# A change to a kernel

A Trainium2 kernel in raw Bass for eight cores. Each change is traced through the code before it is run; then its result is given, and at the end why.

## The inputs

The reference program's inputs, by name, type and shape, before any split over the cores:

~~~text
x: float32 [8, 64, 256, 4]
x_txt: int32 [8, 77]
L0_tok_Wq_w: float32 [64, 64]
L0_tok_Wq_b: float32 [64]
L0_tok_Wk_w: float32 [64, 64]
L0_tok_Wk_b: float32 [64]
L0_tok_Wv_w: float32 [64, 64]
L0_tok_Wv_b: float32 [64]
L0_tok_w_bias: float32 [256, 256]
L0_tok_out_w: float32 [256, 256]
L0_tok_out_b: float32 [256]
L0_tok_ln_g: float32 [256]
L0_tok_ln_b: float32 [256]
L0_tok_local_mask: bool [256, 256]
L0_txt_emb_table: float32 [50257, 64]
L0_txt_conv_w: float32 [3, 64, 64]
L0_txt_conv_b: float32 [64]
L0_txt_spos0: float32 [64, 64]
L0_txt_spos1: float32 [64, 64]
L0_attn_q_proj_weight: float32 [256, 256]
L0_attn_k_proj_weight: float32 [256, 256]
L0_attn_v_proj_weight: float32 [256, 256]
L0_attn_o_proj_weight: float32 [256, 256]
L0_ffn_w_gate: int32 [768, 256]
L0_ffn_w_up: int32 [768, 256]
L0_ffn_w_down: int32 [256, 768]
~~~

## The kernel

This version passes the check below. Parts that the changes do not touch are left out, as marked.

~~~python
from contextlib import ExitStack
import numpy as np
import concourse.bass as bass
from concourse import mybir
CORES = 8
F, L, H4 = 64, 256, 4
MODEL = H4 * F
T = 77
S = L + T
HEADS, HD = 16, 16
HIDDEN = 768
P = 128
CH = MODEL // P
HC = HIDDEN // P
TILES = [(0, P), (P, P), (2 * P, T)]
QT = S // 3
QTE = QT + QT % 2
QW = [S, S - P, T]
QOFF = [0, S, 2 * S - P]
PW = sum(QW)
SB = -(-S // 32)
# ... lines 22 to 28 stand in the diff
BIG = 256.0
BY_TENSOR = (0, 1, 3, 5)
FIRST = {1: [("W", 0, 0), ("W", 0, 1), ("W", 1, 0), ("W", 1, 1)], 6: [("F", 2, 0)], 7: [("V", 1, 0)]}
BETWEEN = {1: [("Q", 3, 0)], 2: [("Q", 5, 0)],
           3: [("W", 2, 0)], 5: [("V", 0, 1), ("V", 0, 2)], 7: [("V", 1, 1), ("V", 1, 2)]}
AFTER = {1: [("K", 3, 0)], 2: [("K", 5, 0)], 3: [("W", 2, 1)], 4: [("V", 0, 0)]}
def _step(i):
    units = [("T", i - 2, 0)] if i >= 2 else []
    units += [("M", i, 1)] + FIRST.get(i, []) + [("X", i - 1, 0)]
    if i >= 2:
        units += [("T", i - 2, 1)]
# ... lines 40 to 46 left out
UNITS += [("T", 6, 0), ("X", 7, 0), ("T", 6, 1), ("V", 2, 0), ("T", 7, 0), ("V", 2, 1), ("T", 7, 1), ("V", 2, 2),
# ... lines 48 to 56 left out
def read_out(unit):
    kind, pr, f = unit
    return {"P": ("low_ready", 2 * pr + 2), "M": ("row_max", 2 * pr + f + 1),
            "T": ("exp_done", 3 * pr + 2 * f + 1)}[kind]
FFN_ORDER = (2, 0, 1)
def build(nc, x_mix, x_flat, tokens, pos, wkvq, wbt, maskt, outw, rows3,
          emb, convw, spos, wqkv_t, wo_t, select, shift_rows, wgu, wd, out):
    f32, bf16, f16 = mybir.dt.float32, mybir.dt.bfloat16, mybir.dt.float16
    i32, u8 = mybir.dt.int32, mybir.dt.uint8
    ALU, ACT, AX = mybir.AluOpType, mybir.ActivationFunctionType, mybir.AxisListType
    ctx = ExitStack()
    with ctx:
        def sb(name, shape, dt=f32):
            return ctx.enter_context(nc.sbuf_tensor(name, shape, dt))
        ident = sb("ident", [P, P])
# ... lines 72 to 77 left out
        resid = sb("resid", [P, 3, MODEL])
        tok_sb = sb("tok_sb", [T, 1], i32)
        pos_sb = sb("pos_sb", [T, F])
        emb_sb = sb("emb_sb", [T, F])
        conv_sb = sb("conv_sb", [F + 1, 3, F])
        spos_sb = sb("spos_sb", [P, F])
        xcT = sb("xcT", [F + 1, T + 2])
        selx = sb("selx", [T, 2, F])
        smx = sb("smx", [T, 2])
# ... lines 87 to 93 stand in the diff
        wb_sb = sb("wb_sb", [P, 2, L])
        mask_sb = sb("mask_sb", [P, 2, L], u8)
        wbm = sb("wbm", [P, 2, L])
        ew = sb("ew", [P, 2, L])
        outw_sb = sb("outw_sb", [P, CH, MODEL])
        rows_sb = sb("rows_sb", [P, 3, MODEL])
        ekv = sb("ekv", [P, 2, 2, MODEL])
        tq = sb("tq", [P, CH, L])
        sg = sb("sg", [P, CH, L])
        rden = sb("rden", [P, CH, L])
        gd = sb("gd", [P, CH, L])
        yT = sb("yT", [P, CH, L])
        hg = sb("hg", [P, 2, MODEL])
        st_m, mv_m, ve_m, rs_m = sb("st_m", [P, 2, 6]), sb("mv_m", [P, 2, 2]), sb("ve_m", [P, 2]), sb("rs_m", [P, 2])
        st_a, mv_a, ve_a, rs_a = sb("st_a", [P, 3, 6]), sb("mv_a", [P, 3, 2]), sb("ve_a", [P, 3]), sb("rs_a", [P, 3])
        st_f, mv_f, ve_f, rs_f = sb("st_f", [P, 3, 6]), sb("mv_f", [P, 3, 2]), sb("ve_f", [P, 3]), sb("rs_f", [P, 3])
        wqkv_sb = sb("wqkv_sb", [P, 3, CH, MODEL])
        wo_sb = sb("wo_sb", [P, 2, MODEL])
        sel_sb = sb("sel_sb", [P, 4, 4, P], f16)
        shift_sb = sb("shift_sb", [P, 1])
        xln = sb("xln", [P, 3, MODEL])
        xlnT = sb("xlnT", [P, CH, S])
        q_hi, q_lo, k_hi, k_lo = (sb(n, [P, CH, S], f16) for n in ("q_hi", "q_lo", "k_hi", "k_lo"))
# ... lines 117 to 125 left out
        scale = sb("scale", [P, SB * 32])
        oh = sb("oh", [P, GROUPS, S])
        xlnf = sb("xlnf", [P, 3, MODEL])
        xfh = sb("xfh", [P, CH, S], f16)
        xfl = sb("xfl", [P, CH, S], f16)
# ... lines 131 to 135 left out
        ost = sb("ost", [P, 3, MODEL])
        wgu_sb = sb("wgu_sb", [P, 2, CH, HIDDEN], f16)
        wd_sb = sb("wd_sb", [P, HC, MODEL], f16)
        ones = nc.const_aps.tensor(1.0, [P, 512], bf16)
        PAIRS = [ctx.enter_context(nc.psum_tensor(f"banks{i}", [P, 1024], f32)) for i in range(4)]
        bank = [PAIRS[i // 2][:, 512 * (i % 2):512 * (i % 2) + 512] for i in range(8)]
        VALUES = (bank[0][:, 0:MODEL], bank[1][:, 0:MODEL], bank[7][:, 0:MODEL])
        RES = (bank[2][:, 0:MODEL], bank[5][:, 0:MODEL], bank[6][:, 0:MODEL])
        def stack_bank(u):
            return {0: bank[2:4], 1: bank[4:6]}.get(u[1], (bank[7], bank[7]))["QK".index(u[0])]
        WV = (bank[7], bank[7], bank[3], bank[4])
        MAXIMA = bank[6][:, 0:3 * QTE // 2].bitcast(f16)
        XFT = (bank[7], bank[4], bank[3])
        LAST = (slice(0, P), slice(P, S))
        LAST_HEADS = (slice(2 * P, S), slice(0, 2 * P))
# ... lines 151 to 161 stand in the diff
        mt_tr shifted st_mm exp_done selected pv_mm norm_steps normed joined oproj_mm resid_kept
        ffn_bn ffn_aggr ffn_eps ffn_rstd ffn_applied fxt_tr
        fx_hi fx_lo gate_mm up_mm tanh_done a_ready h_ready h_hi h_lo h_last h_hi_last h_lo_last
        down_mm final_ready out_stored""".split()
        names += [f"stacks_{pr}" for pr in range(HPAIRS) if pr not in BY_TENSOR]
        s = {n: ctx.enter_context(nc.semaphore(n)) for n in names}
        block = ctx.enter_context(nc.Block())
        @block.sync
# ... lines 170 to 186 stand in the diff
            sp.wait_ge(s["stack_consts"], 1)
            for pr in range(HPAIRS):
                if pr in BY_TENSOR:
                    continue
                c, row = pr // 4, 2 * HD * (pr % 4)
                for halved, parts in (("high_ready", ((QS, q_hi, (0, 1)), (KS, k_hi, (0, 2)))),
                                      ("low_ready", ((QS, q_lo, (2,)), (KS, k_lo, (1,))))):
                    for qk, (stack, src, slots) in enumerate(parts):
                        sp.wait_ge(s[halved], 2 * c + qk + 1)
                        for slot in slots:
                            sp.dma_start(stack[slot:P:4, pr, 0:S], src[row:row + 2 * HD, c, :]) \
                                .then_inc(s[f"stacks_{pr}"], 16)
            sp.wait_ge(s["final_ready"], 2)
            sp.dma_start(out[0:2 * P, :].rearrange("(t p) m -> p t m", t=2), ost[:, 0:2, :]) \
                .then_inc(s["out_stored"], 16)
            sp.wait_ge(s["final_ready"], 3)
            sp.dma_start(out[2 * P:S, :], ost[0:T, 2, :]).then_inc(s["out_stored"], 16)
            sp.wait_ge(s["out_stored"], 32)
# ... lines 205 to 211 stand in the diff
            g.memset(ident_h[:, :], 0.0).then_inc(s["consts_ready"], 1)
            pool.wait_ge(s["consts_ready"], 4)
            for m in (ident, identb, ident_h):
                g.affine_select(out=m[:, :], in_=m[:, :], compare_op=ALU.not_equal, fill=1.0, base=0,
                                pattern=[[-1, P]], channel_multiplier=1).then_inc(s["consts_ready"], 1)
            g.affine_select(out=causal[:, :], in_=causal[:, :], compare_op=ALU.is_ge, fill=MASKED, base=0,
                            pattern=[[-1, QT]], channel_multiplier=1).then_inc(s["consts_ready"], 1)
            pool.wait_ge(s["loaded_tok"], 16)
            g.indirect_dma_start(emb_sb[:, :], None, emb, bass.IndirectOffsetOnAxis(tok_sb[:, 0:1], 0)) \
                .then_inc(s["gathered"], 16)
            g.memset(nhalf[:, :], -0.5)
            g.memset(half[:, :], 0.5).then_inc(s["consts_ready"], 1)
            g.memset(V[:, :, :, :], 0.0).then_inc(s["zeros_ready"], 1)
            pool.wait_ge(s["zeros_ready"], 1)
# ... lines 226 to 252 stand in the diff
                    pool.wait_ge(s["mt_tr"], pr - 1)
                m = mx[0:QT, pr, :, :]
                hi, lo = (mhl[0:QT, pr % 2, :, :].rearrange("p t (e w) -> p t e w", e=2)[:, :, :, 3 + 4 * n]
                          for n in range(2))
                g.tensor_scalar(hi, m, -1.0 / BIG, None, ALU.mult).then_inc(s["maxima_ready"], 1)
                pool.wait_ge(s["maxima_ready"], 3 * pr + 1)
                g.tensor_scalar(mbig[0:QT, :, :], hi, BIG, None, ALU.mult).then_inc(s["maxima_ready"], 1)
                pool.wait_ge(s["maxima_ready"], 3 * pr + 2)
                g.tensor_tensor(lo, m, mbig[0:QT, :, :], ALU.add).then_inc(s["maxima_ready"], 1)
            for u in UNITS:
# ... lines 263 to 265 left out
                if kind != "T":
                    continue
                for kt in ((0,), (1, 2))[f]:
                    rows = TILES[kt][1]
                    pool.wait_ge(s["exp_done"], 3 * pr + kt + 1)
                    blk = probs[0:rows, pr, :, QOFF[kt]:QOFF[kt] + rows]
                    g.affine_select(out=blk, in_=blk, compare_op=ALU.is_ge, fill=0.0, base=0,
                                    pattern=[[0, 2], [1, rows]], channel_multiplier=-1).then_inc(s["selected"], 1)
            for n, t in enumerate(FFN_ORDER):
                inverse_root("ffn", t, n + 1, ve_f, rs_f)
            for c in range(HC - 1):
                pool.wait_ge(s["h_hi"], c + 1)
                g.tensor_tensor(hTl[:, c, :], hh[:, c % 2, :], hTh[:, c, :], ALU.subtract).then_inc(s["h_lo"], 1)
# ... lines 279 to 292 stand in the diff
            act.wait_ge(s["consts_ready"], 9)
# ... lines 294 to 315 stand in the diff
                a.copy(xlnT[:, :, t0:t0 + rows], XT[n][:, 0:CH * P].rearrange("p (c w) -> p c w", c=CH)[:, :, 0:rows]) \
                    .then_inc(s["xt_copied"], 1)
            def high_halves(pr):
                for qk, dst in enumerate((q_hi, k_hi)):
                    act.wait_ge(s["qk_mm"], 2 * pr + qk + 1)
                    a.copy(dst[:, pr, :], PAIRS[(0, 3)[pr]][:, 512 * qk:512 * qk + S]).then_inc(s["high_ready"], 1)
            def query_stack(pr, src):
                act.wait_ge(s["stack_mm"], 2 * BY_TENSOR.index(pr) + 1)
                a.copy(QS[:, pr, 0:S], src[:, 0:S]).then_inc(s["stacked"], 1)
            def key_stack(pr, src):
                act.wait_ge(s["stack_mm"], 2 * BY_TENSOR.index(pr) + 2)
                a.activation(KS[:, pr, 0:S], src[:, 0:S], ACT.Identity, bias=shift_sb[:, 0:1]).then_inc(s["stacked"], 1)
            def value_copies(t):
                act.wait_ge(s["v_mm"], t + 1)
                rows = TILES[t][1]
                for b in range(2):
                    last = a.copy(V[0:rows, t, :, :].rearrange("p (c b j) w -> p c b j w", b=2, j=4)
# ... lines 333 to 337 left out
            for u in UNITS:
# ... lines 339 to 347 left out
                elif kind == "T":
                    pair = PAIRS[place(u)]
                    act.wait_ge(s["st_mm"], 2 * pr + f + 1)
                    for kt in ((0,), (1, 2))[f]:
                        rows, off = TILES[kt][1], (0, 0, QW[1])[kt]
                        a.activation(probs[0:rows, pr, :, QOFF[kt]:QOFF[kt] + QW[kt]],
                                     pair[0:rows, :].rearrange("p (e w) -> p e w", e=2)[:, :, off:off + QW[kt]],
                                     ACT.Exp, scale=HD ** -0.5).then_inc(s["exp_done"], 1)
            for n, t in enumerate(FFN_ORDER):
                t0, rows = TILES[t]
                act.wait_ge(s["fxt_tr"], n + 1)
                a.copy(xfh[:, :, t0:t0 + rows], XFT[n][:, 0:CH * P].rearrange("p (c w) -> p c w", c=CH)[:, :, 0:rows]) \
                    .then_inc(s["fx_hi"], 1)
            act.wait_ge(s["ffn_applied"], len(TILES))
            for t, (_, rows) in enumerate(TILES):
                a.copy(resid[0:rows, t, :], RES[t][0:rows, :]).then_inc(s["resid_kept"], 1)
            for c in range(HC + 1):
                if c < HC:
# ... lines 366 to 368 left out
                    a.activation(tg[:, c % 2, :], GATE_UP[c % 2][0][:, 0:S], ACT.Tanh, scale=0.5 / 127.0) \
                        .then_inc(s["tanh_done"], 1)
                if 0 < c < HC:
                    act.wait_ge(s["h_ready"], c)
                    a.copy(hTh[:, c - 1, :], hh[:, (c - 1) % 2, :]).then_inc(s["h_hi"], 1)
            for n, r in enumerate(LAST):
                act.wait_ge(s["h_last"], n + 1)
                a.copy(hTh[:, HC - 1, r], hh[:, (HC - 1) % 2, r]).then_inc(s["h_hi_last"], 1)
# ... lines 377 to 389 stand in the diff
                v.tensor_tensor(ekv[:, t, 0, :].rearrange("p (h d) -> p h d", h=H4),
                                ekv[:, t, 1, :].rearrange("p (h d) -> p h d", h=H4),
# ... lines 392 to 428 stand in the diff
                def sums(self, t, src):
                    rows = TILES[t][1]
                    v.bn_stats(self.st[0:rows, t, :], src).then_inc(s[self.name + "_bn"], 1)
                def moments(self, t, count):
                    rows = TILES[t][1]
                    dve.wait_ge(s[self.name + "_bn"], count)
                    v.bn_aggr(self.mv[0:rows, t, :], self.st[0:rows, t, :]).then_inc(s[self.name + "_aggr"], 1)
                def add_eps(self, t, tiles):
                    rows = TILES[t][1]
                    dve.wait_ge(s[self.name + "_aggr"], tiles)
                    v.tensor_scalar(self.ve[0:rows, t:t + 1], self.mv[0:rows, t, 1:2], EPS, None, ALU.add) \
                        .then_inc(s[self.name + "_eps"], 1)
                def apply(self, t, count, src, dst):
                    rows = TILES[t][1]
                    dve.wait_ge(s[self.name + "_rstd"], count)
                    v.tensor_scalar(dst[0:rows, t, :], src, self.mv[0:rows, t, 0:1], self.rs[0:rows, t:t + 1],
                                    ALU.subtract, ALU.mult).then_inc(s[self.name + "_applied"], 1)
            mix = Norm("mix", st_m, mv_m, ve_m, rs_m)
            att = Norm("att", st_a, mv_a, ve_a, rs_a)
            ffn = Norm("ffn", st_f, mv_f, ve_f, rs_f)
            def mixed(t):
                return bank[1 + t][:, 0:MODEL]
            def gain(t):
                dve.wait_ge(s["mix_aggr"], t + 1)
                v.scalar_tensor_tensor(out=hg[:, t, :], in0=mixed(t), scalar=mv_m[:, t, 0:1], in1=rows_sb[:, 1, :],
                                       op0=ALU.subtract, op1=ALU.mult).then_inc(s["mix_gain"], 1)
            def shift(t):
                dve.wait_ge(s["mix_rstd"], t + 1)
                dve.wait_ge(s["mix_gain"], t + 1)
                v.scalar_tensor_tensor(out=resid[:, t, :], in0=hg[:, t, :], scalar=rs_m[:, t:t + 1],
# ... lines 459 to 490 stand in the diff
            t0, rows = TILES[2]
            dve.wait_ge(s["xt_tr"], 3)
            v.tensor_copy(xlnT[:, :, t0:t0 + rows],
                          XT[2][:, 0:CH * P].rearrange("p (c w) -> p c w", c=CH)[:, :, 0:rows]) \
                .then_inc(s["xt_copied_last"], 1)
            def low_halves(c):
                pair = PAIRS[(0, 3)[c]]
                for qk, (hi, lo) in enumerate(((q_hi, q_lo), (k_hi, k_lo))):
                    dve.wait_ge(s["high_ready"], 2 * c + qk + 1)
                    v.tensor_tensor(lo[:, c, :], pair[:, 512 * qk:512 * qk + S], hi[:, c, :], ALU.subtract) \
                        .then_inc(s["low_ready"], 1)
            def row_max(u, pair):
# ... lines 503 to 505 left out
                for t, off in (((0, 0), (1, QT)), ((2, 0),))[f]:
                    last = v.tensor_reduce(mx[0:QT, pr, t, :], both[:, :, off:off + QT * (t + 1)], axis=AX.X,
                                           op=ALU.max)
                last.then_inc(s["row_max"], 1)
            def shift_queries(pr):
                dve.wait_ge(s["mt_tr"], pr + 1)
                q3 = QS[:, pr, 0:S].rearrange("p (t w) -> p t w", t=3)
                v.tensor_tensor(q3, q3, MAXIMA.rearrange("p (t w) -> p t w", t=3)[:, :, 0:QT], ALU.add) \
# ... lines 514 to 517 left out
            def invert_sums(g):
                dve.wait_ge(s["norm_steps"], 3 * g + 1)
                v.reciprocal(denr[:, g % 2, :, g % 2],
                             denT[:, :].rearrange("p (b c) -> p b c", c=32)[:, :, HD * (1 - g % 2)]) \
                    .then_inc(s["norm_steps"], 1)
            def spread_inverses(g):
                dve.wait_ge(s["norm_steps"], 3 * g + 2)
                v.transpose(scale[:, :], denr[:, g % 2, :, :].unsqueeze(3).to_broadcast([P, SB, 2, HD])) \
                    .then_inc(s["norm_steps"], 1)
            def normalise(g):
                dve.wait_ge(s["norm_steps"], 3 * g + 3)
                for r in (slice(0, S),) if g < GROUPS - 1 else LAST_HEADS:
                    v.tensor_tensor(oh[:, g, r], scale[:, r], WV[g][:, r], ALU.mult).then_inc(s["normed"], 1)
            def join(g, r, count):
                dve.wait_ge(s["normed"], count)
                v.tensor_tensor(oh[:, g, r], oh[:, g, r], oh[:, g + 1, r], ALU.add).then_inc(s["joined"], 1)
            low_halves(0)
            dve.wait_ge(s["stack_mm"], 1)
            v.tensor_copy(QS[:, 0, 0:S], bank[2][:, 0:S]).then_inc(s["first_queries"], 1)
            for u in UNITS:
# ... lines 538 to 554 left out
                elif u == ("X", HPAIRS - 1, 0):
# ... lines 556 to 559 left out
                    join(0, slice(0, S), 2)
# ... lines 561 to 565 left out
            for n, r in enumerate(LAST_HEADS):
# ... lines 567 to 569 left out
            def ffn_sums(t, parts):
                dve.wait_ge(s["oproj_mm"], parts)
                ffn.sums(t, attended(t))
            def low_half(n):
                t0, rows = TILES[FFN_ORDER[n]]
                dve.wait_ge(s["fx_hi"], n + 1)
                v.tensor_tensor(xfl[:, :, t0:t0 + rows],
                                XFT[n][:, 0:CH * P].rearrange("p (c w) -> p c w", c=CH)[:, :, 0:rows],
                                xfh[:, :, t0:t0 + rows], ALU.subtract).then_inc(s["fx_lo"], 1)
            ffn_sums(2, 1)
            ffn.moments(2, 1)
            ffn_sums(0, 2)
            ffn.add_eps(2, 1)
            ffn.moments(0, 2)
            ffn_sums(1, 3)
            ffn.add_eps(0, 2)
            ffn.moments(1, 3)
            ffn.add_eps(1, 3)
            ffn.apply(2, 1, attended(2), xlnf)
            ffn.apply(0, 2, attended(0), xlnf)
            ffn.apply(1, 3, attended(1), xlnf)
# ... lines 591 to 593 left out
            for c in range(HC):
                gate, up = GATE_UP[c % 2]
                dve.wait_ge(s["tanh_done"], c + 1)
                v.scalar_tensor_tensor(out=ag[:, c % 2, :], in0=tg[:, c % 2, :], scalar=1.0, in1=gate[:, 0:S],
                                       op0=ALU.add, op1=ALU.mult).then_inc(s["a_ready"], 1)
# ... lines 599 to 602 left out
                for n, r in enumerate((slice(0, S),) if c < HC - 1 else LAST):
                    v.scalar_tensor_tensor(out=hh[:, c % 2, r], in0=ag[:, c % 2, r], scalar=HSCALE / (2 * 127.0 ** 2),
                                           in1=up[:, r], op0=ALU.mult, op1=ALU.mult) \
                        .then_inc(s["h_ready" if c < HC - 1 else "h_last"], 1)
            for n, r in enumerate(LAST):
                dve.wait_ge(s["h_hi_last"], n + 1)
                v.tensor_tensor(hTl[:, HC - 1, r], hh[:, (HC - 1) % 2, r], hTh[:, HC - 1, r], ALU.subtract) \
                    .then_inc(s["h_lo_last"], 1)
            for t, (_, rows) in enumerate(TILES):
                dve.wait_ge(s["down_mm"], t + 1)
                v.scalar_tensor_tensor(out=ost[0:rows, t, :], in0=DOWN[t][0:rows, 0:MODEL],
                                       scalar=1.0 / (127.0 * HSCALE), in1=resid[0:rows, t, :],
                                       op0=ALU.mult, op1=ALU.add).then_inc(s["final_ready"], 1)
        @block.tensor
        def _(pe):
            mm, tr = nc.tensor.matmul, nc.tensor.transpose
# ... lines 619 to 677 stand in the diff
            keep_warm(bank[4], WARM_NORM[0])
            def project(dst, qk, c, t0, cols):
                for kc in range(CH):
                    last = mm(dst[:, t0:t0 + cols], wqkv_sb[:, qk, kc, P * c:P * c + P], xlnT[:, kc, t0:t0 + cols],
                              start=(kc == 0), stop=(kc == CH - 1))
                return last
            def values(t, kc):
                t0, rows = TILES[t]
                dst = VALUES[t]
                last = mm(dst[0:rows, :], xlnT[:, kc, t0:t0 + rows], wqkv_sb[:, 2, kc, :], start=(kc == 0),
                          stop=(kc == CH - 1), skip_group_check=True)
                if kc == CH - 1:
                    last.then_inc(s["v_mm"], 1)
            pe.wait_ge(s["loaded_qkv"], 16)
            def columns(n):
                pe.wait_ge(s["att_applied"], n + 1)
                rows = TILES[n][1]
                for c in range(CH):
                    last = tr(XT[n][:, P * c:P * c + rows], xln[0:rows, n, P * c:P * c + P], ident[0:rows, 0:rows])
# ... lines 697 to 706 left out
            keep_warm(bank[5], WARM_NORM[1])
# ... lines 708 to 719 left out
            def stack(pr, qk, dst):
# ... lines 721 to 723 left out
                mm(dst[:, 0:S], sel_sb[:, pr % 4, 2 * qk, :], hi[:, c, :], start=True, stop=False)
                pe.wait_ge(s["low_ready"], 2 * c + qk + 1)
                mm(dst[:, 0:S], sel_sb[:, pr % 4, 2 * qk + 1, :], lo[:, c, :], start=False, stop=True) \
                    .then_inc(s["stack_mm"], 1)
            def scores_by_query(u, pair):
# ... lines 729 to 735 left out
                for n, (t, off) in enumerate((((0, 0), (1, QT)), ((2, 0),))[f]):
                    for e in range(2):
                        dst, r = pair[0:QT, 512 * e:512 * e + 512], slice(STK * e, STK * e + STK)
                        mm(dst[:, off:off + QT * (t + 1)], QS[r, pr, QT * t:QT * t + QT], KS[r, pr, 0:QT * (t + 1)],
                           start=(n == 0), stop=False, skip_group_check=True)
                for e in range(2):
                    dst = pair[0:QT, 512 * e:512 * e + S]
                    if f == 0:
                        at = dst.rearrange("p (b w) -> p b w", b=3)[:, 0:3:2, :]
                        mask = causal[0:QT, :].unsqueeze(1).to_broadcast([QT, 2, QT])
                    else:
                        at, mask = dst[:, 2 * QT:S], causal[0:QT, :]
                    last = mm(at, identb[0:QT, 0:QT], mask, start=False, stop=True, skip_group_check=True)
                last.then_inc(s["row_max_mm"], 1)
            def maxima_to_rows(u):
# ... lines 751 to 756 left out
                for t in range(3):
                    last = tr(MAXIMA[:, QTE * t:QTE * t + QT], mhl[0:QT, pr % 2, t, :],
                              ident_h[0:QT, 0:QT])
                last.then_inc(s["mt_tr"], 1)
            def scores_by_key(u, pair):
                _, pr, f = u
                pe.wait_ge(s["shifted"], pr + 1)
                for n, kt in enumerate(((0,), (1, 2))[f]):
                    t0, rows = TILES[kt]
                    for e in range(2):
                        r = slice(STK * e, STK * e + STK)
                        off = 512 * e + (0, 0, QW[1])[kt]
                        last = mm(pair[0:rows, off:off + QW[kt]], KS[r, pr, t0:t0 + rows], QS[r, pr, t0:S],
                                  start=(n == 0), stop=True, skip_group_check=True)
                last.then_inc(s["st_mm"], 1)
            def weighted_values(u):
                _, g, kt = u
                t0, rows = TILES[kt]
                pe.wait_ge(s["selected"], 3 * (2 * g + 1) + kt + 1)
                for j in range(4):
                    last = mm(WV[g][32 * j:32 * j + 32, t0:S], V[0:rows, kt, 4 * g + j, :],
                              probs[0:rows, 2 * g + j // 2, j % 2, QOFF[kt]:QOFF[kt] + QW[kt]],
                              start=(kt == 0), stop=(kt == len(TILES) - 1), skip_group_check=True)
                if kt == len(TILES) - 1:
                    last.then_inc(s["pv_mm"], 1)
            def residual_tokens(f):
                for t in ((0, 1), (2,))[f]:
                    rows = TILES[t][1]
                    mm(RES[t][0:rows, :], ident[0:rows, 0:rows], resid[0:rows, t, :], start=True, stop=False,
                       skip_group_check=True)
            def out_projection(g, f):
                pe.wait_ge(s["joined"], 3 - f if g else 1)
                for t in ((0, 1), (2,))[f]:
                    t0, rows = TILES[t]
                    last = mm(RES[t][0:rows, :], oh[:, g, t0:t0 + rows], wo_sb[:, g // 2, :], start=False,
# ... lines 792 to 797 left out
            for u in UNITS:
# ... lines 799 to 817 left out
                elif kind == "X":
                    maxima_to_rows(u)
                elif kind == "T":
# ... lines 821 to 835 left out
                elif kind == "F":
                    keep_warm(bank[6], pr)
# ... lines 838 to 846 left out
            keep_warm(bank[0], WARM_FFN)
            def ffn_columns(n):
# ... lines 849 to 851 left out
                for c in range(CH):
                    last = tr(XFT[n][:, P * c:P * c + rows], xlnf[0:rows, t, P * c:P * c + P], ident[0:rows, 0:rows])
                last.then_inc(s["fxt_tr"], 1)
            def first_chunk(n, x, halved):
                t0, rows = TILES[FFN_ORDER[n]]
                pe.wait_ge(s[halved], n + 1)
                for gu, done in enumerate(("gate_mm", "up_mm")):
                    for kc in range(CH):
                        last = mm(GATE_UP[0][gu][:, t0:t0 + rows], wgu_sb[:, gu, kc, 0:P], x[:, kc, t0:t0 + rows],
                                  start=(kc == 0 and x is xfh), stop=(kc == CH - 1 and x is xfl), skip_group_check=True)
# ... lines 862 to 864 left out
            keep_warm(bank[0], 1)
            ffn_columns(1)
            pe.wait_ge(s["loaded_ffw"], 32)
# ... lines 868 to 873 left out
            def ffn_product(dst, gu, c, name):
                for kc in range(CH):
                    for x in (xfh, xfl):
                        last = mm(dst[:, 0:S], wgu_sb[:, gu, kc, P * c:P * c + P], x[:, kc, :],
                                  start=(kc == 0 and x is xfh), stop=(kc == CH - 1 and x is xfl))
                last.then_inc(s[name], 1)
            for c in range(1, HC + 3):
# ... lines 881 to 889 left out
                if c >= 3:
                    k = c - 3
                    def down(x, t):
                        t0, rows = TILES[t]
                        return mm(DOWN[t][0:rows, 0:MODEL], x[:, k, t0:t0 + rows], wd_sb[:, k, :],
# ... lines 895 to 907 left out
def kernel(**inputs):
# ... lines 909 to 912 left out
    def halves(w):
        return w.T.reshape(-1, P, w.shape[0]).transpose(1, 0, 2)
    select = np.zeros((4, 2, HD, 4, 4, 2, HD, 4), np.float16)
    pairs, dims = np.arange(4)[:, None], np.arange(HD)[None, :]
    for which, slots in enumerate(((0, 1), (2,), (0, 2), (1,))):
# ... lines 918 to 920 left out
    shift_rows = np.zeros((2, HD, 4, 1), np.float32)
    shift_rows[:, 0, 3] = BIG
    shift_rows[:, 1, 3] = -1.0
    depth = F // 2
    angle = np.arange(T, dtype=np.float32)[:, None] * \
        (np.float32(1.0) / np.float32(2500) ** (np.arange(depth, dtype=np.float32)[None, :] / np.float32(depth)))
    pos = np.concatenate([np.sin(angle), np.cos(angle)], -1).astype(np.float32)
    conv = np.concatenate([x["L0_txt_conv_w"].transpose(1, 0, 2), np.zeros((1, 3, F), np.float32)], 0)
    conv[F, 2, :] = x["L0_txt_conv_b"]
    wo = x["L0_attn_o_proj_weight"].T.reshape(2, 2, 4, HD, MODEL).transpose(2, 1, 3, 0, 4)
    wkvq = np.concatenate([np.concatenate([x[f"L0_tok_W{n}_w"].T, x[f"L0_tok_W{n}_b"][None]], 0) for n in "kvq"], 1)
    shared = dict(
        pos=pos, wkvq=wkvq,
        wbt=halves(x["L0_tok_w_bias"]), maskt=halves(x["L0_tok_local_mask"]),
        outw=x["L0_tok_out_w"].reshape(CH, P, MODEL).transpose(1, 0, 2),
        rows3=np.broadcast_to(np.stack([x["L0_tok_out_b"], x["L0_tok_ln_g"], x["L0_tok_ln_b"]])[None],
                              (P, 3, MODEL)),
        emb=x["L0_txt_emb_table"], convw=conv,
        spos=np.concatenate([x["L0_txt_spos0"], x["L0_txt_spos1"]], 0),
        wqkv_t=np.stack([halves(x[f"L0_attn_{n}_proj_weight"]) for n in "qkv"], 1),
        wo_t=wo.reshape(P, 2, MODEL),
        select=select.reshape(P, 4, 4, P), shift_rows=shift_rows.reshape(P, 1),
        wgu=np.stack([halves(x["L0_ffn_w_gate"]), halves(x["L0_ffn_w_up"])], 1),
        wd=halves(x["L0_ffn_w_down"]),
# ... lines 945 to 951 stand in the diff
    nc = bacc.Bacc("TRN2", target_bir_lowering=False, num_devices=1)
    shared = {n: np.ascontiguousarray(a) for n, a in shared.items()}
    sent = [{f"in_{n}": a for n, a in shared.items()} for _ in range(CORES)]
    for core in range(CORES):
        sent[core].update({f"in_{n}": np.ascontiguousarray(a[core]) for n, a in own.items()})
    args = {}
# ... lines 958 to 960 left out
    args["out"] = nc.dram_tensor("out", (S, MODEL), mb.dt.float32, kind="ExternalOutput").ap()
    build(nc, **args)
    r = run_bass_kernel_spmd(nc, sent, core_ids=list(range(CORES)))
    return np.stack([r.results[core]["out"] for core in range(CORES)])
~~~

## The check

Each version is built for the chip and then run in the instruction-level simulator with its race detector on. The run must end, and the outputs must be finite and agree with the reference within bounds. A version can fail by a data race, a semaphore race, a deadlock, NaN or inf, wrong values, a read of memory that it has not written, or a refusal by the build. The simulator fills memory that was never written with NaN and refuses most reads of bytes that still belong to an earlier tile.

## Change 1, to the kernel above

~~~diff
--- before.py
+++ after.py
@@ -22,7 +22,7 @@
 EPS = 1e-5
 MASKED = -1e30
 HSCALE = 0.5
-WARM, WARM_NORM, WARM_FFN = 6, (10, 2), 7
+WARM, WARM_NORM, WARM_FFN = (3, 3, 2), (6, 2), 7
 HPAIRS = HEADS // 2
 STK = 64
 GROUPS = HEADS // 4
@@ -87,7 +87,7 @@
         ssum = sb("ssum", [T, 2])
         srec = sb("srec", [T, 2])
         selT = sb("selT", [P, T])
-        xs = sb("xs", [F + 1, H4, L])
+        xs = sb("xs", [F + 1, 2, H4, P])
         xf = sb("xf", [P, 2, MODEL])
         xfb = sb("xfb", [P, 2, MODEL])
         wkvq_sb = sb("wkvq_sb", [F + 1, 3 * F])
@@ -151,11 +151,11 @@
         GATE_UP = (bank[0:2], bank[4:6])
         DOWN = (bank[2], bank[3], bank[6])
         XT = bank[3:6]
-        names = """loaded_tok loaded_x loaded_wkvq loaded_wb xfb_ready loaded_text loaded_xf loaded_rows
+        names = """loaded_tok loaded_x loaded_x_rest loaded_wkvq loaded_wb loaded_mask xfb_ready loaded_text loaded_xf loaded_rows
         loaded_outw loaded_qkv loaded_sel loaded_shift loaded_wo loaded_ffw consts_ready zeros_ready gathered
         dve_consts mix_consts ew_ready
-        kv_mm q_mm ek_ready ekv_ready tq_ready sg_ready den_mm num_mm den_inverse gate_by_den gate_last y_ready mixout_mm
-        mix_bn mix_aggr mix_eps mix_gain mix_rstd resid_ready text_step text_tr text_mm text_act
+        kv_mm q_mm ek_ready ekv_ready tq_ready sg_ready den_mm num_mm den_inverse gate_by_den y_ready mixout_mm
+        mix_bn mix_aggr mix_eps mix_gain mix_rstd resid_ready text_step text_shifted text_tr text_mm text_act
         att_bn att_aggr att_eps att_rstd att_applied
         xt_tr xt_copied xt_copied_last qk_mm high_ready low_ready stack_consts stack_mm first_queries stacked
         v_mm v_ready row_max_mm row_max maxima_ready
@@ -170,17 +170,16 @@
         def _(sp):
             def load(dst, src, name):
                 sp.dma_start(dst, src).then_inc(s[name], 16)
-            load(xs[0:F, :, :], x_mix, "loaded_x")
-            load(wkvq_sb[:, :], wkvq, "loaded_wkvq")
+            load(xs[0:F, 0, :, :], x_mix[:, 0, :, :], "loaded_x")
+            load(xs[0:F, 1, :, :], x_mix[:, 1, :, :], "loaded_x_rest")
             load(wb_sb[:, :, :], wbt, "loaded_wb")
-            load(mask_sb[:, :, :], maskt, "loaded_wb")
             load(xf[:, :, :], x_flat, "loaded_xf")
             load(rows_sb[:, :, :], rows3, "loaded_rows")
-            load(shift_sb[:, :], shift_rows, "loaded_shift")
             load(pos_sb[:, :], pos, "loaded_text")
             load(conv_sb[:, :, :], convw, "loaded_text")
+            load(shift_sb[:, :], shift_rows, "loaded_shift")
+            load(outw_sb[:, :, :], outw, "loaded_outw")
             load(spos_sb[:, :], spos, "loaded_text")
-            load(outw_sb[:, :, :], outw, "loaded_outw")
             load(wqkv_sb[:, :, :, :], wqkv_t, "loaded_qkv")
             load(sel_sb[:, :, :, :], select, "loaded_sel")
             load(wo_sb[:, :, :], wo_t, "loaded_wo")
@@ -205,7 +204,6 @@
         @block.gpsimd
         def _(pool):
             g = nc.gpsimd
-            pool.dma_start(tok_sb[:, :], tokens).then_inc(s["loaded_tok"], 16)
             g.memset(ident[:, :], 0.0).then_inc(s["consts_ready"], 1)
             g.memset(identb[:, :], 0.0).then_inc(s["consts_ready"], 1)
             g.memset(causal[:, :], 0.0).then_inc(s["consts_ready"], 1)
@@ -226,27 +224,35 @@
             for b in range(2):
                 g.memset(V.rearrange("p t (c b j) w -> p t c b j w", b=2, j=4)[:, :, :, b, :, HD * (1 - b)], 1.0) \
                     .then_inc(s["zeros_ready"], 1)
-            pool.wait_ge(s["loaded_xf"], 16)
-            pool.wait_ge(s["loaded_rows"], 16)
-            g.tensor_tensor(xfb[:, :, :], xf[:, :, :], rows_sb[:, 0:1, :].to_broadcast([P, 2, MODEL]), ALU.add) \
-                .then_inc(s["xfb_ready"], 1)
-            pool.wait_ge(s["sg_ready"], 1)
-            for n in range(3):
-                t, c = n // CH, n % CH
-                pool.wait_ge(s["den_inverse"], n + 1)
+            def biased_input(t):
+                pool.wait_ge(s["loaded_xf"], 16)
+                pool.wait_ge(s["loaded_rows"], 16)
+                g.tensor_tensor(xfb[:, t, :], xf[:, t, :], rows_sb[:, 0, :], ALU.add).then_inc(s["xfb_ready"], 1)
+            def gate(t, c):
+                pool.wait_ge(s["den_inverse"], CH * t + c + 1)
                 r = slice(P * t, P * t + P)
                 g.tensor_tensor(gd[:, c, r], rden[:, c, r], sg[:, c, r], ALU.mult).then_inc(s["gate_by_den"], 1)
-            pool.dma_start(wgu_sb[:, :, :, :], wgu).then_inc(s["loaded_ffw"], 16)
-            pool.dma_start(wd_sb[:, :, :], wd).then_inc(s["loaded_ffw"], 16)
             def inverse_root(name, t, count, ve, rs):
                 rows = TILES[t][1]
                 pool.wait_ge(s[name + "_eps"], count)
                 g.tensor_tensor(rs[0:rows, t:t + 1], ve[0:rows, t:t + 1], nhalf[0:rows, 0:1], ALU.pow) \
                     .then_inc(s[name + "_rstd"], 1)
-            for t in range(2):
-                inverse_root("mix", t, t + 1, ve_m, rs_m)
+            pool.wait_ge(s["sg_ready"], 1)
+            gate(0, 0)
+            gate(0, 1)
+            biased_input(0)
+            gate(1, 0)
+            gate(1, 1)
+            biased_input(1)
+            inverse_root("mix", 0, 1, ve_m, rs_m)
+            pool.wait_ge(s["text_step"], 2)
+            g.tensor_tensor(selx[:, :, :], resid[0:T, 2, :].rearrange("p (k w f) -> p k w f", k=2, w=2)[:, :, 0, :],
+                            smx[:, :].unsqueeze(2).to_broadcast([T, 2, F]), ALU.subtract).then_inc(s["text_shifted"], 1)
+            inverse_root("mix", 1, 2, ve_m, rs_m)
             for t in range(3):
                 inverse_root("att", t, t + 1, ve_a, rs_a)
+            pool.dma_start(wgu_sb[:, :, :, :], wgu).then_inc(s["loaded_ffw"], 16)
+            pool.dma_start(wd_sb[:, :, :], wd).then_inc(s["loaded_ffw"], 16)
             def split_max(pr):
                 pool.wait_ge(s["row_max"], 2 * pr + 2)
                 if pr >= 2:
@@ -279,14 +285,17 @@
         @block.scalar
         def _(act):
             a = nc.scalar
+            act.dma_start(wkvq_sb[:, :], wkvq).then_inc(s["loaded_wkvq"], 16)
+            act.dma_start(mask_sb[:, :, :], maskt).then_inc(s["loaded_mask"], 16)
+            act.dma_start(tok_sb[:, :], tokens).then_inc(s["loaded_tok"], 16)
             a.activation(wake[0:1, :], ones[0:1, 0:1], ACT.Exp).then_inc(s["ew_ready"], 1)
-            act.wait_ge(s["mix_consts"], 1)
-            a.activation(ew[:, :, :], wbm[:, :, :], ACT.Exp).then_inc(s["ew_ready"], 1)
             for t in range(2):
                 act.wait_ge(s["kv_mm"], t + 1)
                 a.activation(ekv[:, t, 1, :].rearrange("p (h d) -> p h d", h=H4),
                              bank[t].rearrange("p (h w d) -> p h w d", h=H4, w=2)[:, :, 0, :], ACT.Exp) \
                     .then_inc(s["ek_ready"], 1)
+            act.wait_ge(s["mix_consts"], 1)
+            a.activation(ew[:, :, :], wbm[:, :, :], ACT.Exp).then_inc(s["ew_ready"], 1)
             act.wait_ge(s["q_mm"], 1)
             a.activation(tq[:, :, :], bank[2].rearrange("p (c l) -> p c l", c=CH), ACT.Tanh, scale=0.5) \
                 .then_inc(s["tq_ready"], 1)
@@ -294,22 +303,24 @@
             act.wait_ge(s["tq_ready"], 1)
             a.activation(sg[:, :, :], tq[:, :, :], ACT.Identity, bias=half[:, 0:1], scale=0.5) \
                 .then_inc(s["sg_ready"], 1)
-            act.wait_ge(s["text_tr"], 1)
-            act.wait_ge(s["dve_consts"], 2)
-            a.copy(xcT[0:F, 2:T + 2], bank[6][0:F, 0:T]).then_inc(s["text_act"], 1)
             act.wait_ge(s["loaded_shift"], 16)
             act.wait_ge(s["dve_consts"], 4)
             a.activation(KS[:, 1:HPAIRS, :], QS[:, 1:HPAIRS, :], ACT.Identity, bias=shift_sb[:, 0:1]) \
                 .then_inc(s["stack_consts"], 1)
-            act.wait_ge(s["text_step"], 4)
+            act.wait_ge(s["text_tr"], 1)
+            act.wait_ge(s["dve_consts"], 2)
+            a.copy(xcT[0:F, 2:T + 2], bank[6][0:F, 0:T]).then_inc(s["text_act"], 1)
+            text = resid[0:T, 2, :].rearrange("p (k w f) -> p k w f", k=2, w=2)
+            act.wait_ge(s["text_mm"], 1)
+            a.copy(text[:, 1, 0, :], bank[7][0:T, 0:F]).then_inc(s["text_act"], 1)
+            act.wait_ge(s["text_shifted"], 1)
             a.activation(selx[:, :, :], selx[:, :, :], ACT.Exp).then_inc(s["text_act"], 1)
             act.wait_ge(s["text_tr"], 2)
             a.copy(selT[:, :], bank[6][:, P:P + T]).then_inc(s["text_act"], 1)
-            act.wait_ge(s["text_step"], 6)
+            act.wait_ge(s["text_step"], 4)
             act.wait_ge(s["text_mm"], 2)
             for k, src in enumerate((bank[7][0:T, F:2 * F], bank[6][0:T, L:L + F])):
-                a.activation(resid[0:T, 2, :].rearrange("p (k w f) -> p k w f", k=2, w=2)[:, k, 1, :], src, ACT.Copy,
-                             scale=srec[:, k:k + 1]).then_inc(s["text_act"], 1)
+                a.activation(text[:, k, 1, :], src, ACT.Copy, scale=srec[:, k:k + 1]).then_inc(s["text_act"], 1)
             for n in range(2):
                 t0, rows = TILES[n]
                 act.wait_ge(s["xt_tr"], n + 1)
@@ -377,13 +388,14 @@
         @block.vector
         def _(dve):
             v = nc.vector
-            v.memset(xs[F:F + 1, :, :], 1.0).then_inc(s["dve_consts"], 1)
+            v.memset(xs[F:F + 1, :, :, :], 1.0).then_inc(s["dve_consts"], 1)
             v.memset(xcT[0:F, 0:2], 0.0)
             v.memset(xcT[F:F + 1, :], 1.0).then_inc(s["dve_consts"], 1)
             v.memset(mhl[:, :, :, :], 0.0).then_inc(s["dve_consts"], 1)
             v.memset(QS[:, 1:HPAIRS, :], 0.0).then_inc(s["dve_consts"], 1)
             v.memset(denr[:, :, :, :], 0.0).then_inc(s["dve_consts"], 1)
-            dve.wait_ge(s["loaded_wb"], 32)
+            dve.wait_ge(s["loaded_wb"], 16)
+            dve.wait_ge(s["loaded_mask"], 16)
             v.tensor_tensor(wbm[:, :, :], wb_sb[:, :, :], mask_sb[:, :, :], ALU.mult).then_inc(s["mix_consts"], 1)
             for t in range(2):
                 dve.wait_ge(s["ek_ready"], t + 1)
@@ -392,37 +404,25 @@
                                 bank[t].rearrange("p (h w d) -> p h w d", h=H4, w=2)[:, :, 1, :],
                                 ALU.mult).then_inc(s["ekv_ready"], 1)
             xe_x1 = resid[0:T, 2, :].rearrange("p (k w f) -> p k w f", k=2, w=2)
+            def average(t):
+                r = slice(P * t, P * t + P)
+                dve.wait_ge(s["num_mm"], t + 1)
+                dve.wait_ge(s["gate_by_den"], CH * t + CH)
+                v.tensor_tensor(yT[:, :, r], gd[:, :, r],
+                                bank[(5, 0)[t]][:, 0:MODEL].rearrange("p (c l) -> p c l", c=CH), ALU.mult).then_inc(s["y_ready"], 1)
+            def invert(t, c):
+                dve.wait_ge(s["den_mm"], CH * t + c + 1)
+                v.reciprocal(rden[:, c, P * t:P * t + P], bank[3 + t][:, P * c:P * c + P]) \
+                    .then_inc(s["den_inverse"], 1)
+            invert(0, 0)
+            invert(0, 1)
+            invert(1, 0)
             dve.wait_ge(s["loaded_text"], 48)
             dve.wait_ge(s["gathered"], 16)
             v.scalar_tensor_tensor(out=xe_x1[:, 0, 0, :], in0=emb_sb[:, :], scalar=float(F) ** 0.5, in1=pos_sb[:, :],
                                    op0=ALU.mult, op1=ALU.add).then_inc(s["text_step"], 1)
-            def average(t):
-                r = slice(P * t, P * t + P)
-                dve.wait_ge(s["num_mm"], t + 1)
-                dve.wait_ge(s["gate_by_den"], t + 2)
-                v.tensor_tensor(yT[:, :, r], gd[:, :, r],
-                                bank[(5, 0)[t]][:, 0:MODEL].rearrange("p (c l) -> p c l", c=CH), ALU.mult).then_inc(s["y_ready"], 1)
-            def invert(t, c):
-                v.reciprocal(rden[:, c, P * t:P * t + P], bank[3 + t][:, P * c:P * c + P]) \
-                    .then_inc(s["den_inverse"], 1)
-            dve.wait_ge(s["den_mm"], 1)
-            invert(0, 0)
-            invert(0, 1)
-            dve.wait_ge(s["den_mm"], 2)
-            invert(1, 0)
             average(0)
-            dve.wait_ge(s["text_mm"], 1)
-            v.tensor_copy(xe_x1[:, 1, 0, :], bank[7][0:T, 0:F]).then_inc(s["text_step"], 1)
             invert(1, 1)
-            dve.wait_ge(s["text_step"], 2)
-            v.tensor_reduce(smx[:, :], xe_x1[:, :, 0, :], axis=AX.X, op=ALU.max).then_inc(s["text_step"], 1)
-            dve.wait_ge(s["den_inverse"], 4)
-            v.tensor_tensor(gd[:, 1, P:L], rden[:, 1, P:L], sg[:, 1, P:L], ALU.mult).then_inc(s["gate_last"], 1)
-            dve.wait_ge(s["text_step"], 3)
-            v.tensor_tensor(selx[:, :, :], xe_x1[:, :, 0, :], smx[:, :].unsqueeze(2).to_broadcast([T, 2, F]),
-                            ALU.subtract).then_inc(s["text_step"], 1)
-            dve.wait_ge(s["gate_last"], 1)
-            average(1)
             class Norm:
                 def __init__(self, name, st, mv, ve, rs):
                     self.name, self.st, self.mv, self.ve, self.rs = name, st, mv, ve, rs
@@ -459,32 +459,35 @@
                                        in1=rows_sb[:, 2, :], op0=ALU.mult, op1=ALU.add).then_inc(s["resid_ready"], 1)
             dve.wait_ge(s["mixout_mm"], 1)
             mix.sums(0, mixed(0))
-            dve.wait_ge(s["text_act"], 2)
-            v.tensor_reduce(ssum[:, :], selx[:, :, :], axis=AX.X, op=ALU.add).then_inc(s["text_step"], 1)
             mix.moments(0, 1)
             mix.add_eps(0, 1)
-            dve.wait_ge(s["text_step"], 5)
-            v.reciprocal(srec[:, :], ssum[:, :]).then_inc(s["text_step"], 1)
+            average(1)
             gain(0)
+            dve.wait_ge(s["text_act"], 2)
+            v.tensor_reduce(smx[:, :], xe_x1[:, :, 0, :], axis=AX.X, op=ALU.max).then_inc(s["text_step"], 1)
+            shift(0)
             dve.wait_ge(s["mixout_mm"], 2)
             mix.sums(1, mixed(1))
-            mix.moments(1, 2)
-            shift(0)
-            mix.add_eps(1, 2)
             dve.wait_ge(s["resid_ready"], 1)
             att.sums(0, resid[:, 0, :])
+            mix.moments(1, 2)
+            att.moments(0, 1)
+            mix.add_eps(1, 2)
+            att.add_eps(0, 1)
             gain(1)
-            att.moments(0, 1)
+            dve.wait_ge(s["text_act"], 3)
+            v.tensor_reduce(ssum[:, :], selx[:, :, :], axis=AX.X, op=ALU.add).then_inc(s["text_step"], 1)
             shift(1)
-            att.add_eps(0, 1)
-            dve.wait_ge(s["text_act"], 5)
-            att.sums(2, resid[0:T, 2, :])
+            dve.wait_ge(s["text_step"], 3)
+            v.reciprocal(srec[:, :], ssum[:, :]).then_inc(s["text_step"], 1)
+            att.apply(0, 1, resid[:, 0, :], xln)
             dve.wait_ge(s["resid_ready"], 2)
             att.sums(1, resid[:, 1, :])
-            att.apply(0, 1, resid[:, 0, :], xln)
-            att.moments(2, 2)
-            att.moments(1, 3)
-            att.add_eps(1, 3)
+            att.moments(1, 2)
+            att.add_eps(1, 2)
+            dve.wait_ge(s["text_act"], 6)
+            att.sums(2, resid[0:T, 2, :])
+            att.moments(2, 3)
             att.add_eps(2, 3)
             att.apply(1, 2, resid[:, 1, :], xln)
             att.apply(2, 3, resid[0:T, 2, :], xln)
@@ -619,59 +622,61 @@
             def keep_warm(dst, n):
                 for _ in range(n):
                     mm(dst, ones[:, 0:P], ones, start=True, stop=True)
-            for b in (7, 3, 4):
-                keep_warm(bank[b], WARM // 3)
+            for b, n in zip((7, 3, 4), WARM):
+                keep_warm(bank[b], n)
             pe.wait_ge(s["dve_consts"], 1)
-            pe.wait_ge(s["loaded_x"], 16)
             pe.wait_ge(s["loaded_wkvq"], 16)
-            for t in range(2):
+            for t, name in enumerate(("loaded_x", "loaded_x_rest")):
+                pe.wait_ge(s[name], 16)
                 for h in range(H4):
-                    last = mm(bank[t][:, P * h:P * h + P], xs[:, h, P * t:P * t + P], wkvq_sb[:, 0:2 * F],
+                    last = mm(bank[t][:, P * h:P * h + P], xs[:, t, h, :], wkvq_sb[:, 0:2 * F],
                               start=True, stop=True)
                 last.then_inc(s["kv_mm"], 1)
             for h in range(H4):
-                last = mm(bank[2][F * (h % 2):F * (h % 2) + F, L * (h // 2):L * (h // 2) + L],
-                          wkvq_sb[:, 2 * F:3 * F], xs[:, h, :], start=True, stop=True)
+                last = mm(bank[2][F * (h % 2):F * (h % 2) + F, L * (h // 2):L * (h // 2) + L].rearrange("p (t l) -> p t l", t=2),
+                          wkvq_sb[:, 2 * F:3 * F], xs[:, :, h, :], start=True, stop=True)
             last.then_inc(s["q_mm"], 1)
-            def averages(dst, nd, t, name):
+            def average(dst, nd, t, c):
+                for kt in range(2):
+                    last = mm(dst[:, P * c:P * c + P], ekv[:, kt, nd, P * c:P * c + P], ew[:, kt, P * t:P * t + P],
+                              start=(kt == 0), stop=(kt == 1))
+                return last
+            def denominators(t):
                 for c in range(CH):
-                    for kt in range(2):
-                        last = mm(dst[:, P * c:P * c + P], ekv[:, kt, nd, P * c:P * c + P], ew[:, kt, P * t:P * t + P],
-                                  start=(kt == 0), stop=(kt == 1))
-                last.then_inc(s[name], 1)
+                    average(bank[3 + t], 1, t, c).then_inc(s["den_mm"], 1)
+            def numerators(t):
+                for c in range(CH):
+                    last = average(bank[(5, 0)[t]], 0, t, c)
+                last.then_inc(s["num_mm"], 1)
             pe.wait_ge(s["ew_ready"], 2)
             pe.wait_ge(s["ek_ready"], 2)
-            averages(bank[3], 1, 0, "den_mm")
-            averages(bank[4], 1, 1, "den_mm")
+            denominators(0)
+            pe.wait_ge(s["ekv_ready"], 2)
+            numerators(0)
+            denominators(1)
+            numerators(1)
             pe.wait_ge(s["consts_ready"], 8)
             pe.wait_ge(s["text_step"], 1)
             tr(bank[6][0:F, 0:T], resid[0:T, 2, 0:F], ident[0:T, 0:T]).then_inc(s["text_tr"], 1)
-            pe.wait_ge(s["ekv_ready"], 2)
-            averages(bank[5], 0, 0, "num_mm")
+            def mixer_out(t):
+                pe.wait_ge(s["y_ready"], t + 1)
+                for c in range(CH):
+                    mm(bank[1 + t][:, 0:MODEL], yT[:, c, P * t:P * t + P], outw_sb[:, c, :], start=(c == 0), stop=False)
+                pe.wait_ge(s["xfb_ready"], t + 1)
+                mm(bank[1 + t][:, 0:MODEL], ident[:, :], xfb[:, t, :], start=False, stop=True) \
+                    .then_inc(s["mixout_mm"], 1)
+            pe.wait_ge(s["loaded_outw"], 16)
+            mixer_out(0)
             pe.wait_ge(s["text_act"], 1)
             for tap in range(3):
                 last = mm(bank[7][0:T, 0:F], xcT[:, tap:tap + T], conv_sb[:, tap, :], start=(tap == 0), stop=(tap == 2))
             last.then_inc(s["text_mm"], 1)
-            def residual(t):
-                mm(bank[1 + t][:, 0:MODEL], ident[:, :], xfb[:, t, :], start=True, stop=False)
-            def mixer_out(t):
-                pe.wait_ge(s["y_ready"], t + 1)
-                for c in range(CH):
-                    last = mm(bank[1 + t][:, 0:MODEL], yT[:, c, P * t:P * t + P], outw_sb[:, c, :],
-                              start=False, stop=(c == 1))
-                last.then_inc(s["mixout_mm"], 1)
-            pe.wait_ge(s["xfb_ready"], 1)
-            residual(0)
-            averages(bank[0], 0, 1, "num_mm")
-            pe.wait_ge(s["loaded_outw"], 16)
-            mixer_out(0)
             pe.wait_ge(s["tq_ready"], 1)
-            residual(1)
             mixer_out(1)
-            pe.wait_ge(s["text_act"], 2)
+            pe.wait_ge(s["text_act"], 3)
             tr(bank[6][:, P:P + T], selx[:, :, :].rearrange("p k f -> p (k f)"), ident[0:T, 0:T]) \
                 .then_inc(s["text_tr"], 1)
-            pe.wait_ge(s["text_act"], 3)
+            pe.wait_ge(s["text_act"], 4)
             for k, dst in enumerate((bank[7][0:T, F:2 * F], bank[6][0:T, L:L + F])):
                 last = mm(dst, selT[F * k:F * k + F, :], spos_sb[F * k:F * k + F, :], start=True, stop=True)
             last.then_inc(s["text_mm"], 1)
@@ -945,7 +950,7 @@
     )
     xm = x["x"]
     own = dict(
-        x_mix=xm.transpose(0, 1, 3, 2),
+        x_mix=xm.reshape(CORES, F, 2, P, H4).transpose(0, 1, 2, 4, 3),
         x_flat=xm.transpose(0, 2, 3, 1).reshape(CORES, 2, P, MODEL).transpose(0, 2, 1, 3),
         tokens=x["x_txt"].reshape(CORES, T, 1),
     )
~~~

### Trace

1. Hunks in order.
- `WARM` becomes the tuple (3, 3, 2).
- `xs` becomes [65, 2, 4, 128], the same bytes as before.
- Names: `loaded_x_rest`, `loaded_mask` and `text_shifted` are added; `gate_last` goes.
- SP: `xs` loads in two halves; wkvq, mask and tokens leave SP and Pool for ACT; shift moves behind conv and outw ahead of spos.
- Pool: `xfb` per t, four gates instead of three, the `selx` subtraction, and the wgu/wd DMAs later.
- ACT: three DMAs, `ew` after `ekv`, `KS` constants before the text, and the conv copy.
- DVE: inversions wait per chunk; text and norm steps are reordered.
- PE: `kv_mm` per half, `q` with a 3-D output, `den_mm` per chunk (banks 3, 4), and the residual matmul last (banks 1, 2).
- Host: `x_mix` becomes [64, 2, 4, 128] per core.

2. Layout of `xs`. Host: `xm.reshape(CORES, F, 2, P, H4).transpose(0, 1, 2, 4, 3)` gives index (f, t, h, p) with l = 128t + p. `xs[:, t, h, :]` is [65, 128], the old stationary slice. For q, `xs[:, :, h, :]` is [65, 2, 128], and the output view `"p (t l) -> p t l"` puts column 128t + l where the old l stood. The ones row is written under `dve_consts` 1, which PE awaits. Each half has its own semaphore, awaited before its t; q follows both. This closes.

3. Moved loads. `loaded_wkvq` reaches 16 from ACT, and PE waits 16. `loaded_wb` now has one DMA and DVE waits 16; `loaded_mask` likewise. The tokens DMA increments `loaded_tok`, which Pool awaits before the gather. The three text loads still total 48. Each of the split counts belongs to one DMA, so no other DMA can fill it. Closed.

4. Can the new ACT order block? `kv_mm` 1 and 2 need only loads and `dve_consts` 1. DVE reaches `mix_consts` before it waits on `ek_ready`. Then `ew_ready` 2 releases the denominators. No cycle.

5. Denominators. PE runs `average(bank[3 + t], 1, t, c).then_inc(s["den_mm"], 1)`, so t=0 gives 1, 2 and t=1 gives 3, 4. DVE's `invert(t, c)` waits `CH * t + c + 1`: 1, 2, 3, 4. The columns match, so each value read is complete.

6. What is PE doing when `den_mm` is 1? PE has issued c=0 into `bank[3][:, 0:128]` and goes on, with no wait, to the two c=1 matmuls into `bank[3][:, 128:256]`. DVE leaves `dve.wait_ge(s["den_mm"], 1)` and runs `v.reciprocal(rden[:, 0, 0:128], bank[3][:, 0:128])`. Both touch bank 3 on all four quadrants.
Is there an order between c=1's write and this read? The write's increment is `den_mm` 2, which DVE awaits only in the next `invert`. PE's next wait is `ekv_ready` 2, after the c=1 matmuls, and it concerns other work. Nothing orders the pair.
The Trainium skill's PSUM page says that a TensorE write and a VectorE read in one bank and quadrant collide even at disjoint columns, and that guarding must go by bank and quadrant, not by address. The old code incremented once after both chunks, so its first inversion came after the whole bank. The suspicion stands.

7. The same at t=1: `den_mm` 3 releases `invert(1, 0)` on bank 4 while c=1 writes `bank[4][:, 128:256]`. DVE may arrive late here, but nothing makes it. The second instance stands too. The numerators increment once after both chunks (`num_mm` 1, 2), so banks 5 and 0 are clean.

8. Gates. Pool's four gates wait `den_inverse` 1 to 4. DVE's `average(t)` waits `gate_by_den` 2 or 4. `invert(1, 1)` comes after `average(0)`, which needs only `num_mm` 1 and gates 1 and 2; Pool's `biased_input(0)` needs only loads. `average(1)` needs gate 4, which precedes every text wait on Pool. No deadlock.

9. Mixer output. `mixer_out(t)` starts with c=0 `start=True` and ends with the identity matmul `stop=True`: the same sum as before. Bank 1's earlier readers ended before `ekv_ready` 2, which PE awaited; bank 2's reader is covered by `tq_ready` 1. `xfb_ready` 1, 2 match the tiles.

10. Text chain. DVE makes `text_step` 1 (embedding), 2 (`smx`), 3 (`ssum`), 4 (`srec`). ACT makes `text_act` 1 (xcT), 2 (conv copy), 3 (exp), 4 (`selT`), 5 and 6. PE waits 1, 3, 4; DVE waits 2, 3, 6; ACT waits `text_step` 4 for `srec`; Pool waits `text_step` 2, which follows `text_act` 2, so both halves of its input are written. ACT's exp waits `text_shifted`. Pool's operands are SBUF only, so the bar on PSUM is kept. The conv read of bank 7 ends at `text_act` 2, before PE's write after `text_act` 4.

11. Could Pool's text wait stall the norms? `inverse_root("mix", 0...)` precedes it, and DVE reaches `smx` before `shift(0)`. `inverse_root("mix", 1...)` follows; DVE needs it only in `shift(1)`, after `ssum`, whose exp depends on nothing later. Attention eps and root both go 0, 1, 2, with counts 1, 2, 3, and PE's columns follow that order. Closed.

12. The later wgu/wd DMAs still give `loaded_ffw` 32, and PE awaits 32 near the end. Lines 697 to 719 and others are left out, but the verdict does not need them.

13. Weighing. Values, counts and progress all close. The standing fault is step 6: the DVE read of bank 3 against PE's write to the same bank, unordered on every schedule, and met before any other new hazard. Step 7 repeats it on bank 4. The remaining doubt is whether the detector compares PSUM by bank or only by bytes, since the columns are disjoint. The forecast is a PSUM bank conflict reported as a data race.

Verdict before the run: it fails with a data race (chance of passing: 27 in 100).

### Result

The version failed with a data race.

~~~text
PsumBankConflict: PSUM bank conflict (core 0): DVE READ(banks1) and the earlier PE WRITE(banks1) both use PSUM bank 3, partitions 0-31, and nothing orders them: the earlier instruction is PE instruction #24 and engine DVE is only synchronized with PE instructions through #22.
Prior Instruction I-733 :  PE Matmult out=[dt.float32@banks1_set+640:[[1024, 128], [1, 128]]] in=[dt.float32@ew_set+256:[[512, 128], [1, 128]], dt.float32@ekv_set+896:[[1024, 128], [1, 128]]] start_tensor_calc=False stop_tensor_calc=True tile_size=(128, 128) tile_position=(0, 0)  update:S[den_mm]++1
Current Instruction I-452 : DVE Reciprocal wait:S[den_mm]>=1 out=[dt.float32@rden_set:[[512, 128], [1, 128]]] in=[dt.float32@banks1_set+512:[[1024, 128], [1, 128]]]  update:S[den_inverse]++1
  F
~~~

## Trying a fix

Step 6 found this: DVE's `Reciprocal` reads `banks1_set+512`, bank 3, after `den_mm` 1, while PE #24 writes columns from 640. DVE is synchronized only through #22. Each inversion must await its whole bank; changing `invert` also mends step 7's bank 4.

~~~diff
--- before.py
+++ after.py
@@ -412,5 +412,5 @@
                                 bank[(5, 0)[t]][:, 0:MODEL].rearrange("p (c l) -> p c l", c=CH), ALU.mult).then_inc(s["y_ready"], 1)
             def invert(t, c):
-                dve.wait_ge(s["den_mm"], CH * t + c + 1)
+                dve.wait_ge(s["den_mm"], CH * t + CH)
                 v.reciprocal(rden[:, c, P * t:P * t + P], bank[3 + t][:, P * c:P * c + P]) \
                     .then_inc(s["den_inverse"], 1)
~~~

`invert(0, c)` now waits for `den_mm` 2 and `invert(1, c)` for 4, the increments of the last write to banks 3 and 4. PE reaches 4 after needing only `ekv_ready` 2, which DVE gives before any inversion, so no cycle arises. No space or count changes. The remaining risk is a hidden second fault in the reordered text and norm steps, or in left-out PE lines that now start after an earlier `att_applied` 1. Chance of passing: 86 in 100.

The patched version passed the check.

The run confirms that the race on bank 3 is gone and that no second fault shows in the check; the patched version was not run on a chip. It cures the fault and gives up the overlap of `invert(t, 0)` with c=1's matmuls. Bank 4's wait was not tested alone. "needing only `ekv_ready` 2" is false: PE also waits for `ew_ready` 2 and `ek_ready` 2. There is still no cycle: ACT gives both without waiting for an inversion, and the `mix_consts` that `ew_ready` 2 needs comes from DVE before any inversion. The forecast's `att_applied` risk was a guess at left-out lines.

## Why change 1 failed

The deciding rule is the Trainium skill's, on its PSUM page, and the message confirms that the detector applies it: PSUM is guarded by bank and quadrant, whatever the columns. Before the change, `averages` put its one `den_mm` increment on the last matmul of both chunks, so that no inversion could start while its bank was still being written.

On a chip (not run) overlapping accesses would collide: the PSUM page measures PE writes against VectorE reads raising an error and returning wrong data, disjoint columns included.

The trace in hindsight. The forecast was right. Step 6 decided it, and its finding holds. Step 1's "`kv_mm` per half" is no new increment, since the old loop already incremented it once per t; only the load wait per half is new. Recounted: `den_mm` 1 to 4, `text_act` 1 to 6 and `text_step` 1 to 4 agree with the code.

The result settles step 13's doubt: the detector compares by bank, although the columns are disjoint. The second instance, step 7's bank 4 at t=1, was not reported, the run having stopped first; in the patched version both of its inversions wait for `den_mm` 4. Step 12's counts rest on printed lines; line 707, inside the range it calls left out, is printed, and the verdict needs none of that range. The chance of 27 was too generous for an unordered pair.

To carry over. When one semaphore increment after several matmuls is split into one per matmul group, check whether the groups share a PSUM bank and quadrant. If they do, and nothing else orders the pair, a consumer on another engine that the earlier increment releases conflicts with the later group's writes, even at disjoint columns.
